# A change to a kernel

A Trainium2 kernel in Tile. Each change is traced through the code before it is run; then its result is given, and at the end why.

## The inputs

From the reference program:

~~~python
kernel_name = 'mk_sandwich_d1_jaxref_r8_52352d'
_drawn_inputs = setup_inputs
def setup_inputs(seed: int=0):
    np.random.seed(seed)
    _w = jnp.asarray
    def _L0_attn_setup():
        import jax, jax.numpy as jnp
        import numpy as np
        import math
        B, T, E = (2, 256, 256)
        G, QPG, D = (4, 4, 128)
        def sinusoidal_pe(t, d, dtype):
            pos = jnp.arange(t, dtype=jnp.float32)[:, None]
            i = jnp.arange(0, d, 2, dtype=jnp.float32)
            inv_freq = jnp.exp(-(jnp.log(10000.0) * i / d))
            ang = pos * inv_freq
            pe = jnp.zeros((t, d), dtype=jnp.float32)
            pe = pe.at[:, 0::2].set(jnp.sin(ang)).at[:, 1::2].set(jnp.cos(ang))
            return pe.astype(dtype)
        key = jax.random.key(seed)
        ks = jax.random.split(key, 6)
        s = lambda fan_in: 1.0 / math.sqrt(fan_in)
        return {'x': jax.random.normal(ks[0], (B, T, E), dtype=jnp.float32), 'wq': jax.random.uniform(ks[1], (E, G * QPG * D), jnp.float32, -s(E), s(E)), 'bq': jax.random.uniform(ks[2], (G * QPG * D,), jnp.float32, -s(E), s(E)), 'wkv': jax.random.uniform(ks[3], (E, 2 * G * D), jnp.float32, -s(E), s(E)), 'bkv': jax.random.uniform(ks[4], (2 * G * D,), jnp.float32, -s(E), s(E)), 'wo': jax.random.uniform(ks[5], (G * QPG * D, E), jnp.float32, -s(G * QPG * D), s(G * QPG * D))}
    _L0_attn_in = _L0_attn_setup()
    def _L0_ffn_setup():
        import jax, jax.numpy as jnp
        import numpy as np
        H = 256
        F = 176
        E = 64
        TOP_K = 6
        CAP = 64
        SCALE = 1.0
        F_SH = 2 * F
        B, S = (1, 256)
        key = jax.random.key(seed)
        ks = jax.random.split(key, 8)
        s = 0.02
        return {'hidden_states': jax.random.normal(ks[0], (B, S, H), jnp.float32), 'gate_w': jax.random.normal(ks[1], (E, H), jnp.float32) * s, 'w_gate': jax.random.normal(ks[2], (E, H, F), jnp.float32) * s, 'w_up': jax.random.normal(ks[3], (E, H, F), jnp.float32) * s, 'w_down': jax.random.normal(ks[4], (E, F, H), jnp.float32) * s, 'sh_gate': jax.random.normal(ks[5], (F_SH, H), jnp.float32) * s, 'sh_up': jax.random.normal(ks[6], (F_SH, H), jnp.float32) * s, 'sh_down': jax.random.normal(ks[7], (H, F_SH), jnp.float32) * s}
    _L0_ffn_in = _L0_ffn_setup()
    _d = {'L0_attn_x': _L0_attn_in['x'], 'L0_attn_wq': _L0_attn_in['wq'], 'L0_attn_bq': _L0_attn_in['bq'], 'L0_attn_wkv': _L0_attn_in['wkv'], 'L0_attn_bkv': _L0_attn_in['bkv'], 'L0_attn_wo': _L0_attn_in['wo'], 'L0_ffn_gate_w': _L0_ffn_in['gate_w'], 'L0_ffn_w_gate': _L0_ffn_in['w_gate'], 'L0_ffn_w_up': _L0_ffn_in['w_up'], 'L0_ffn_w_down': _L0_ffn_in['w_down'], 'L0_ffn_sh_gate': _L0_ffn_in['sh_gate'], 'L0_ffn_sh_up': _L0_ffn_in['sh_up'], 'L0_ffn_sh_down': _L0_ffn_in['sh_down']}
    _x0 = _d['L0_attn_x']
    _d['L0_attn_x'] = jax.random.normal(jax.random.fold_in(jax.random.key(seed), 1), (8, 512, 256), dtype=_x0.dtype)
    del _x0
    return _d
def setup_inputs(seed=0):
    import zlib
    import numpy as np
    out = dict(_drawn_inputs(seed))
    spreads = {}
    factors = {'L0_attn_bq': 2.822,
     'L0_ffn_gate_w': 3.506,
     'L0_ffn_w_gate': 2.861,
     'L0_ffn_w_up': 2.748,
     'L0_ffn_w_down': 2.758}
    for name, (base, spread) in spreads.items():
        noise = np.random.default_rng([zlib.crc32(name.encode()), seed]).standard_normal(out[name].shape)
        drawn = base * np.exp(spread * noise) if base else spread * noise
        out[name] = jnp.asarray(drawn.astype(out[name].dtype))
    for name, factor in factors.items():
        out[name] = (out[name] * factor).astype(out[name].dtype)
    return out
~~~

## The kernel

This version passes the check below. Parts that the changes do not touch are left out, as marked.

~~~python
import itertools
import math
from contextlib import ExitStack
import concourse.bass as bass
import concourse.tile as tile
from concourse import mybir
from concourse._compat import with_exitstack
from concourse.bass import ds, ts
from concourse.masks import make_identity
F32 = mybir.dt.float32
U32 = mybir.dt.uint32
I32 = mybir.dt.int32
# ... lines 13 to 16 left out
P = 128
B, T, E = 8, 512, 256
NT = B * T
NI = T // P
BS = 32
AT = [0, 4, 7, 9]
NB = AT[-1] + 1
NC = E // P
G, QPG, D = 4, 4, 128
NH = G * QPG
NX, F, TOPK, CAP = 64, 176, 6, 64
FC = F // 2
NM = NX // 2
FSH = 2 * F
SH_CHUNKS = [(0, 128), (128, 128), (256, 96)]
EPS = 1e-5
NEG = -3.0e38
BIG = 3.0e38
ROW = E + NX
WARM = 14
# ... lines 37 to 42 stand in the diff
    nc = tc.nc
    PSUM = bass.MemoryType.PSUM
    const = ctx.enter_context(tc.tile_pool(name="const", bufs=1))
# ... lines 46 to 52 stand in the diff
    x1_d = dram.tile([NT, E], F32, tag="x1_d", name="x1_d")
    xg_d = dram.tile([ET_ROWS + 1, ROW], F32, tag="xg_d", name="xg_d")
# ... lines 55 to 60 stand in the diff
    nc.gpsimd.memset(mhalf, -0.5)
    mhalf_abs = const.tile([P, NI], F32, tag="mhalf_abs", name="mhalf_abs")
    nc.gpsimd.memset(mhalf_abs, 0.5)
    def norm_scales(tiles, name):
        n = len(tiles)
        st = small.tile([P, n, 6], F32, tag="st", name=f"st_{name}")
# ... lines 67 to 86 left out
    def rows_of(d, first):
        return d[first : first + T, :].rearrange("(i p) e -> p i e", p=P)
# ... lines 89 to 94 left out
    def transpose_rows(dst, rows, name):
        for c in range(NC):
            pt = ps_s.tile([P, T], F32, tag="s", name=f"pt_{name}_{c}")
            for i in range(NI):
                nc.tensor.transpose(pt[:, ts(i, P)], rows[:, i, ts(c, P)], ident)
            (on_act, on_dve)[c](dst[:, c, :], pt)
    readings = []
    def exchange_rows(dst, rows, blocks, ex):
        for i in range(NI):
            nc.vector.transpose(blocks[:, :, :, i, :].rearrange("p k c t -> p c k t"),
                                rows[:, i, :E].rearrange("p (c k t) -> p c k t", c=NC, t=BS))
        for a in range(NI):
            nc.sync.dma_start(out=ex[:, a, :].rearrange("(k s) f -> s k f", s=BS),
                              in_=blocks[ts(a, BS)].rearrange("s k c i t -> s k (c i t)"))
        readings.append(lambda: nc.sync.dma_start(out=dst().rearrange("p a c i t -> p (a c i t)"),
                                                  in_=ex.rearrange("p a f -> p (a f)")))
    def in_order(xt, c):
        return xt[:, c, :] if len(xt.shape) == 3 else xt[:, :, c, :, :].rearrange("p a i t -> p i a t")
    def as_taken(out, xt):
        return out if len(xt.shape) == 3 else out.rearrange("p (i a t) -> p i a t", i=NI, a=NI)
    with ExitStack() as part:
        def pool(name, bufs):
            return part.enter_context(tc.tile_pool(name=name, bufs=bufs))
        wpool = pool("weights", 1)
        p1 = pool("p1", 1)
        p2 = pool("p2", 2)
        p3 = pool("p3", 2)
        ET = mybir.EngineType
        order = ExitStack()
        order.enter_context(tc.manual_schedule(engines={ET.PE, ET.DVE, ET.Activation, ET.Pool, ET.SP}))
# ... lines 125 to 128 left out
        def load_x(b):
            t = p2.tile([P, NI, E], F32, tag="x", name=f"x_{b}")
            rows = x[ts(b, T), :].rearrange("(i p) e -> p i e", p=P)
# ... lines 132 to 145 left out
        bq_sb = load(bq_t, [D, NH], "bq_sb")
        pe_sb = load(pe_t, [D, T], "pe_sb")
        bv_sb = load(bv.partition_broadcast(P), [P, G * D], "bv_sb")
        wq_sb = [load(wq[:, ts(g, QPG * D)].rearrange("(c p) n -> p c n", p=P), [P, NC, QPG * D], f"wq_sb{g}")
# ... lines 150 to 171 left out
        for odd in range(2):
            nc.gpsimd.memset(offs[ts(odd, CAP), :], float(NT + odd * (ET_ROWS + CAP)))
            nc.gpsimd.iota(own[ts(odd, CAP), :], pattern=[[0, 1]], base=0, channel_multiplier=1,
# ... lines 175 to 181 left out
        places = wpool.tile([P, CAP], F32, tag="places", name="places")
        nc.gpsimd.iota(places, pattern=[[1, CAP]], base=1, channel_multiplier=0,
                       allow_small_or_imprecise_dtypes=True)
        turn = wpool.tile([1, NM], F32, tag="turn", name="turn")
        nc.gpsimd.iota(turn, pattern=[[-1, NM]], base=NM, channel_multiplier=0,
                       allow_small_or_imprecise_dtypes=True)
        def zeros():
# ... lines 189 to 191 left out
            nc.sync.dma_start(out=y_d[ET_ROWS : ET_ROWS + CAP, :], in_=zero[:CAP, :E])
            yield
            for r in range(ET_ROWS + CAP, 2 * (ET_ROWS + CAP), P):
                n = min(P, 2 * (ET_ROWS + CAP) - r)
                nc.sync.dma_start(out=y_d[r : r + n, :], in_=zero[:n, :E])
                yield
        NK = B * NH
        seqs = {}
        live = {}
        po = {}
        def prepare(b):
            s = seqs[b] = {"kt": []}
            def rows():
# ... lines 205 to 207 left out
            def normal():
                mv, rs = s.pop("scales")
# ... lines 210 to 212 left out
            def turn():
                if 0 < b <= EARLY + 1:
                    blocks = p1.tile([P, NI, NC, NI, BS], F32, tag="y", name=f"xb_a{b}")
                    def rows():
                        s["rows"] = p1.tile([P, NI, NC, NI, BS], F32, tag="y", name=f"xr_a{b}")
                        return s["rows"]
                    exchange_rows(rows, s["xn"], blocks, exr_d[0])
                    return
                s["xnt"] = p2.tile([P, NC, T], F32, tag="xnt", name=f"xnt_{b}")
                transpose_rows(s["xnt"], s["xn"], f"a{b}")
            def sort():
                s["xnt"] = p2.tile([P, NC, T], F32, tag="xnt", name=f"xnt_{b}")
# ... lines 225 to 231 stand in the diff
                kt = p2.tile([D, T], F32, tag="kt", name=f"kt_{b}_{g}", bufs=5)
                nc.vector.scalar_tensor_tensor(kt, pk, bk_sb[:, g : g + 1], pe_sb, ALU.add, ALU.add)
                s["kt"].append(kt)
# ... lines 235 to 241 stand in the diff
                nc.vector.tensor_add(s["v"][:, i, :], pv, bv_sb)
            yield rows
            yield scales
            yield normal
            yield turn
            if 0 < b <= EARLY + 1:
                yield sort
            for g in range(G):
                yield lambda g=g: keys(g)
            for i in range(NI):
# ... lines 252 to 264 stand in the diff
            if i == 0:
                l["least"] = small.tile([P, NI], F32, tag="least", name=f"least_{k}")
                l["total"] = small.tile([P, NI], F32, tag="total", name=f"total_{k}")
            psc = ps_s.tile([P, T], F32, tag="s", name=f"psc_{k}_{i}")
            nc.tensor.matmul(psc[:, :w], lhsT=l["qt"][:, ts(i, P)], rhs=seqs[b]["kt"][h // QPG][:, :w],
                             start=True, stop=True)
            e = p2.tile([P, w], F32, tag=f"e{i}", name=f"e_{k}_{i}")
            nc.vector.tensor_tensor_reduce(
                out=e, in0=psc[:, :w], in1=mask[:, T - w :], scale=-1.0 / math.sqrt(D), scalar=BIG,
                op0=ALU.add, op1=ALU.min, accum_out=l["least"][:, i : i + 1])
# ... lines 275 to 277 left out
        def weigh(k):
            l = live[k]
            recip = small.tile([P, NI], F32, tag="recip", name=f"recip_{k}")
            nc.vector.reciprocal(recip, l["total"])
            engine = nc.gpsimd if k < NK - 1 else nc.vector
            for n, e in enumerate(l["e"]):
                engine.tensor_scalar(e, e, recip[:, n : n + 1], 1.0, ALU.mult, ALU.mult)
        def turned(k):
            l = live[k]
            eb = p2.tile([P, NI, NB, BS], F32, tag="eb", name=f"eb_{k}", bufs=1)
            for i in range(NI):
                for js in ([0, 1], [2, 3]):
# ... lines 290 to 294 left out
                    nc.vector.transpose(
                        blocks.rearrange("p c j t -> p j c t"),
                        l["e"][i][:, js[0] * P : (js[-1] + 1) * P].rearrange("p (j c t) -> p j c t", c=NI, t=BS))
            ex = ex_d[k % 2]
            for a in range(NI):
                nc.sync.dma_start(out=ex[:, a, :].rearrange("(c s) f -> s c f", s=BS),
                                  in_=eb[ts(a, BS)].rearrange("s c n t -> s c (n t)"))
            while readings:
                readings.pop()()
            l["et"] = p2.tile([P, NI, NB, BS], F32, tag="et", name=f"et_{k}")
            nc.sync.dma_start(out=l["et"].rearrange("s a n t -> s (a n t)"), in_=ex.rearrange("p a f -> p (a f)"))
        def turned_at_once(k, evictions=(on_act, on_dve) * 2):
            l = live[k]
            l["et"] = p2.tile([P, NI, NB, BS], F32, tag="et", name=f"et_{k}")
            for j in range(NI):
                pt = ps_s.tile([P, NI, NI, BS], F32, tag="s", name=f"pe_{k}_{j}")
                for i in range(j, NI):
                    nc.tensor.transpose(pt[:, i - j, :, :].rearrange("p a t -> p (a t)"), l["e"][i][:, ts(j, P)], ident)
                evictions[j](l["et"][:, :, AT[j] : AT[j] + NI - j, :].rearrange("p a n t -> p n a t"),
                             pt[:, : NI - j, :, :])
# ... lines 315 to 321 stand in the diff
            l["ao"] = p2.tile([D, T], F32, tag="ao", name=f"ao_{k}")
            ao, rows = l["ao"].rearrange("d (i a t) -> d i a t", i=NI, a=NI), pav.rearrange("d a i t -> d i a t")
            if k < NK - 1:
                on_act(ao, rows)
            else:
                on_dve(ao[:, :2], rows[:, :2])
                on_act(ao[:, 2:], rows[:, 2:])
        def project(k):
            b, h = divmod(k, NH)
            if h == 0:
                po[b] = [ps_o.tile([P, 2, E], F32, tag=f"o{n}", name=f"po_{b}_{n}") for n in range(2)]
            ao = live.pop(k)["ao"]
            for i in range(NI):
                nc.tensor.matmul(po[b][i // 2][:, i % 2, :], lhsT=ao[:, ts(i, P)], rhs=wo_sb[:, h, :],
                                 start=h == 0 and i % 2 == 0, stop=h == NH - 1, skip_group_check=True)
        keys = [None]
        def best(dst, src):
            for r in range(0, CAP, 8):
                nc.vector.max(dst[:, r : r + 8], src)
                if r + 8 < CAP:
                    nc.vector.match_replace(out=src, in_to_replace=dst[:, r : r + 8], in_values=src,
                                            imm_value=0.0)
# ... lines 344 to 350 stand in the diff
            nc.vector.tensor_reduce(most, pg, AX.X, ALU.max, negate=True)
            sc = p1.tile([P, NI, NX], F32, tag="sc", name=f"sc_{b}")
            total = small.tile([P, NI], F32, tag="gtotal", name=f"gtotal_{b}")
            for i in range(NI):
                nc.scalar.activation(sc[:, i, :], pg[:, i, :], AF.Exp, bias=most[:, i : i + 1],
                                     accum_out=total[:, i : i + 1])
# ... lines 357 to 360 left out
            left = p1.tile([P, NI, NX], F32, tag="sc", name=f"left_{b}")
# ... lines 362 to 365 left out
            yield
            nc.vector.memset(top[:, :, TOPK:], -1.0)
            for i in range(NI):
                nc.vector.match_replace(out=left[:, i, :], in_to_replace=top[:, i, :],
                                        in_values=xg[:, i, E:ROW], imm_value=-2.0)
            chosen = p1.tile([P, NI, NX], BF16, tag="chosen", name=f"chosen_{b}")
# ... lines 372 to 378 stand in the diff
                        nc.tensor.matmul(pp[:, i, :], lhsT=w, rhs=chosen[:, j, :], start=n == 0,
                                         stop=n == len(terms) - 1)
                base = table["base"]
                at = table["places"] = p1.tile([P, NI, NX], F32, tag="sc", name=f"places_{b}")
                nc.vector.tensor_add(at, pp[:, :NI, :], base.unsqueeze(1).to_broadcast([P, NI, NX]))
                nc.vector.tensor_mul(at, at, chosen)
                if b + 1 < B:
                    table["base"] = p1.tile([P, NX], F32, tag="base", name=f"base_{b + 1}", bufs=2)
                    nc.vector.tensor_add(table["base"], base, pp[:, NI, :])
                nc.sync.dma_start(out=rows_of(lxg_d, b * T - ET_ROWS)[:, :, :ROW], in_=xg)
                nc.sync.dma_start(out=rows_of(lxg_d, b * T - ET_ROWS)[:, :, ROW:], in_=at)
                yield
# ... lines 391 to 397 stand in the diff
            if b == 0:
                keys[0] = p2.tile([P, CAP + T // 2], F32, tag="keys", name="keys_0")
                nc.gpsimd.memset(keys[0][:, :CAP], 0.0)
            now = keys[0]
            nc.vector.scalar_tensor_tensor(now[:, CAP:], keyrow, float(-b * T), pc.rearrange("p j t -> p (j t)"),
                                           ALU.add, ALU.mult)
            keys[0] = p2.tile([P, CAP + T // 2], F32, tag="keys", name=f"keys_{b + 1}")
# ... lines 405 to 411 stand in the diff
            nc.vector.tensor_copy(both[:, CAP:], pm)
            first = p1.tile([NX, CAP], F32, tag="first", name="first")
            yield
# ... lines 415 to 421 stand in the diff
            none = p1.tile([P, NM], F32, tag="none", name="none")
            nc.vector.tensor_scalar(none, pk, 0.0, own, ALU.is_equal, ALU.mult)
            row = p1.tile([P, NM], F32, tag="row", name="row")
            nc.vector.tensor_scalar(row, pk, 0.0, float(ET_ROWS - NT), ALU.is_equal, ALU.mult)
            nc.vector.tensor_sub(row, row, pk)
            idx = p1.tile([P, NM, 2], U32, tag="idx", name="idx")
            nc.vector.tensor_scalar_add(idx[:, :, 0], row, float(NT))
            nc.vector.scalar_tensor_tensor(idx[:, :, 1], row, offs, none, ALU.add, ALU.add)
            table["idx"], table["first"] = idx, first
        def free_slots():
            first, both = table["first"], p1.tile([NX, 2 * CAP], F32, tag="both", name="taken")
            nc.vector.tensor_scalar(both[:, :CAP], first, 0.0, None, ALU.is_gt)
            taken = p1.tile([NX, 1], F32, tag="taken", name="taken_sum")
            nc.vector.tensor_reduce(taken, both[:, :CAP], AX.X, ALU.add)
            nc.vector.tensor_scalar(both[:, CAP:], ident[:NX, :NX], taken, None, ALU.mult)
            onesf = p1.tile([NX, P], F32, tag="onesf", name="onesf")
            nc.vector.memset(onesf, 1.0)
# ... lines 439 to 445 stand in the diff
            nc.vector.tensor_copy(table["base"], pf[:, 0, :])
            any_ = p1.tile([1, NM], F32, tag="any", name="any")
            nc.vector.tensor_reduce(any_, pf[0:1, 1, :].rearrange("o (m k) -> o m k", k=2), AX.X, ALU.max)
            yield
            lst = p1.tile([1, 1 + NM], F32, tag="lst", name="lst")
            nc.vector.tensor_reduce(lst[:, 0:1], any_, AX.X, ALU.add)
            nc.vector.tensor_scalar(lst[:, 0:1], lst[:, 0:1], -1.0, 0.0, ALU.add, ALU.max)
            nc.vector.tensor_mul(any_, any_, turn)
            for r in range(0, NM, 8):
                nc.vector.max(lst[:, 1 + r : 9 + r], any_)
                if r + 8 < NM:
# ... lines 457 to 459 left out
            work = table["work"] = p1.tile([1, 1 + NM], I32, tag="work", name="work")
            nc.vector.tensor_copy(work[:, 0:1], lst[:, 0:1])
            nc.vector.tensor_scalar(lst[:, 1:], lst[:, 1:], -1.0, float(NM), ALU.mult, ALU.add)
            nc.vector.tensor_scalar_min(work[:, 1:], lst[:, 1:], float(NM - 1))
        table, pairs = {}, {}
        def start_pair(m):
            l = pairs[m] = {"m": m}
            l["gx"] = p3.tile([P, ROW], F32, tag="gx", name=f"gx_{m}", bufs=3)
# ... lines 468 to 470 left out
        def load_gate_up(key):
            l, queue = pairs[key], nc.sync if key == "late" else nc.scalar
            m = l["m"]
            l["wgu"] = p3.tile([P, 2, 2, 2, F], F32, name=f"wgu_{key}", **l.get("wgu_at", {"tag": "wgu"}))
            for k, w in enumerate((w_gate, w_up)):
                queue.dma_start(out=l["wgu"][:, :, k, :, :].rearrange("p e c f -> p e (c f)"),
                                in_=w[ds(m * 2, 2)].rearrange("e (p c) f -> p e (c f)", p=P))
        def load_down(key):
            l, queue = pairs[key], nc.sync if key == "late" else nc.scalar
            m = l["m"]
            l["wd"] = p3.tile([FC, 2, 2, E], F32, name=f"wd_{key}", **l.get("wd_at", {"tag": "wd"}))
            queue.dma_start(out=l["wd"].rearrange("p e c h -> p e (c h)"),
                            in_=w_down[ds(m * 2, 2)].rearrange("e (p c) h -> p e (c h)", p=FC))
        def turn_rows(key):
            l = pairs[key]
            pt = ps_s.tile([P, 2, P], F32, tag="s", name=f"ptx_{key}")
            rows = l["gx"][:, :E].rearrange("s (p c) -> s c p", c=2)
            for c in range(2):
                nc.tensor.transpose(pt[:, c, :], rows[:, c, :], ident)
            l["gxt"] = p3.tile([P, 2, P], F32, tag="gxt", name=f"gxt_{key}")
            on_dve(l["gxt"], pt)
            l["gw"] = p3.tile([P, 2], F32, tag="gw", name=f"gw_{key}", bufs=4)
# ... lines 493 to 499 stand in the diff
                                     rhs=l["wgu"][:, e, :, c, :], start=c == 0, stop=c == 1)
            l["hid"] = p3.tile([P, F], F32, tag="xhid", name=f"hid_{key}")
            nc.scalar.activation(l["hid"], pgu[:, 0, :], AF.Tanh, scale=0.5)
            l["pgu"] = pgu
        def gate_up_hidden(key):
            l = pairs[key]
            pgu = l.pop("pgu")
            nc.vector.scalar_tensor_tensor(l["hid"], l["hid"], 1.0, pgu[:, 0, :], ALU.add, ALU.mult)
            nc.vector.scalar_tensor_tensor(l["hid"], l["hid"], 0.5, pgu[:, 1, :], ALU.mult, ALU.mult)
        def turn_hidden(key):
            l = pairs[key]
            pt = ps_s.tile([P, 2, P], F32, tag="s", name=f"pth_{key}")
            cols = l["hid"].rearrange("s (p c) -> s c p", c=2)
            for c in range(2):
                nc.tensor.transpose(pt[:FC, c, :], cols[:, c, :], ident)
            l["ht"] = p3.tile([FC, 2, P], F32, tag="ht", name=f"ht_{key}")
# ... lines 516 to 522 stand in the diff
                                     rhs=l["wd"][:, e, c, :], start=c == 0, stop=c == 1)
            dd = l["dd"] = p3.tile([P, E], F32, tag="dd", name=f"dd_{key}", bufs=3)
            if key == "late":
                on_act(dd, pd)
                return
            for e in range(2):
                rows = slice(e * CAP, (e + 1) * CAP)
                nc.scalar.mul(dd[rows, :], pd[rows, :], l["gw"][rows, e : e + 1])
        def scatter(m):
            nc.gpsimd.indirect_dma_start(
                out=y_d[:, :], out_offset=bass.IndirectOffsetOnAxis(ap=table["idx"][:, m, 1:2], axis=0),
                in_=pairs.pop(m)["dd"], in_offset=None, compute_op=ALU.add)
        def marks(m, scores, places_, name, pool, tag):
            at = small.tile([P, 2, NI, 2], F32, tag="at", name=f"at_{name}")
            for n, t in enumerate((places_, scores)):
                nc.vector.tensor_copy(at[:, n, :, :], t[:, :, ds(m * 2, 2)])
            t = pool.tile([P, 2, NI, 2, CAP], F32, tag=tag, name=f"marks_{name}")
            shape = [P, NI, 2, CAP]
            nc.vector.tensor_tensor(t[:, 0], at[:, 0].unsqueeze(3).to_broadcast(shape),
                                    places.unsqueeze(1).unsqueeze(1).to_broadcast(shape), ALU.is_equal)
            nc.vector.tensor_tensor(t[:, 1], t[:, 0], at[:, 1].unsqueeze(3).to_broadcast(shape), ALU.mult)
            return t[:, 0].rearrange("p i e c -> p i (e c)"), t[:, 1].rearrange("p i e c -> p i (e c)")
        def gather(key, parts):
            pt = ps_s.tile([P, 2, P], F32, tag="s", name=f"ptx_{key}")
            terms = [(xg[:, i, :E].rearrange("s (p c) -> s c p", c=2), mark[:, i, :])
                     for xg, mark in parts for i in range(NI)]
            for c in range(2):
                for n, (rows, mark) in enumerate(terms):
                    nc.tensor.matmul(pt[:, c, :], lhsT=rows[:, c, :], rhs=mark, start=n == 0, stop=n == len(terms) - 1)
            gxt = pairs[key]["gxt"] = p3.tile([P, 2, P], F32, tag="gxt", name=f"gxt_{key}")
            on_dve(gxt, pt)
        def turn_scores(marked, name, pool, tag, bufs=None):
            pt = ps_s.tile([P, T], F32, tag="s", name=f"pgt_{name}")
            for i in range(NI):
                nc.tensor.transpose(pt[:, ts(i, P)], marked[:, i, :], ident)
            gt = pool.tile([P, T], F32, tag=tag, name=f"gt_{name}", bufs=bufs)
            on_act(gt, pt)
            return gt
        def experts():
# ... lines 562 to 564 left out
            for m in range(NM + 5):
                if m < NM:
                    start_pair(m)
                for behind_, step in ((5, down), (3, gate_up), (4, turn_hidden), (1, load_gate_up), (3, load_down)):
                    if 0 <= m - behind_ < NM:
                        step(m - behind_)
                yield
                if 0 <= m - 3 < NM:
                    gate_up_hidden(m - 3)
                if 0 <= m - 5 < NM:
                    scatter(m - 5)
                if 0 <= m - 2 < NM:
# ... lines 577 to 579 left out
                if m == NM + 4:
# ... lines 581 to 595 left out
        def finish(b, tags):
            ys = [q.tile([P, NI, E], F32, tag=tag, name=f"y{n}_{b}") for n, (q, tag) in enumerate(tags[:2])]
            for k in range(2):
                nc.scalar.dma_start(out=ys[k], in_=rows_of(y_d, k * (ET_ROWS + CAP) + b * T))
# ... lines 600 to 611 left out
        def shared(b, xt2, l, banks="mmmmmm"):
            hid = p1.tile([P, len(SH_CHUNKS), T], F32, tag="hid", name=f"hid_{b}")
            banks, todo = iter(banks), {}
            def part(py, n):
                fw = SH_CHUNKS[n][1]
                for i in range(NI):
                    nc.tensor.matmul(py[i // 2][:, i % 2, :], lhsT=hid[:fw, n, ts(i, P)], rhs=sd_sb[:fw, n, :],
                                     start=n == 2 and i % 2 == 0, stop=False, skip_group_check=True)
            def late(py):
                l["y"] = p1.tile([P, NI, E], F32, tag="y", name=f"y_{b}")
                for i in range(NI):
                    nc.tensor.matmul(py[i // 2][:, i % 2, :], lhsT=l["gt"][:, ts(i, P)], rhs=l["dd"], start=False,
                                     stop=True, skip_group_check=True)
                    if i % 2:
                        on_act(l["y"][:, i - 1 : i + 1, :], py[i // 2])
                nc.sync.dma_start(out=rows_of(ly_d, b * T - ET_ROWS), in_=l["y"])
            l |= {"late": late, "part": part, "hidden": lambda n: todo.pop(n)()}
            for n, (f0, fw) in reversed(list(enumerate(SH_CHUNKS))):
                mw = min(P, fw + NX // 2)
# ... lines 631 to 637 stand in the diff
                    pgu.append(pp)
                if fw < P:
                    l["lg"] = p1.tile([NX, T], F32, tag="y", name=f"lg_{b}")
                    on_act(l["lg"][: NX // 2, :], pgu[0][fw:, :])
                    on_act(l["lg"][NX // 2 :, :], pgu[1][fw:, :])
                gs = (p2.tile([P, T], F32, tag="qt", name=f"gs_{b}_{n}") if b == B - 2 and n == 0 else
                      p2.tile([P, T], F32, tag="gs", name=f"gs_{b}_{n}", bufs=1))
                nc.scalar.activation(gs[:fw, :], pgu[0][:fw, :], AF.Tanh, scale=0.5)
                def hidden(n=n, fw=fw, gs=gs, pgu=pgu):
                    nc.vector.scalar_tensor_tensor(gs[:fw, :], gs[:fw, :], 1.0, pgu[0][:fw, :], ALU.add, ALU.mult)
                    nc.vector.scalar_tensor_tensor(hid[:fw, n, :], gs[:fw, :], 0.5, pgu[1][:fw, :], ALU.mult, ALU.mult)
                todo[n] = hidden
                yield
                if b != B - 2 or n == 2:
                    todo.pop(n)()
                    yield
            if b >= B - 2:
                return
            def products(i, py, first, last):
                for n, (f0, fw) in enumerate(SH_CHUNKS):
                    nc.tensor.matmul(py, lhsT=hid[:fw, n, ts(i, P)], rhs=sd_sb[:fw, n, :], start=first and n == 0,
# ... lines 659 to 665 stand in the diff
                    if b >= EARLY:
                        nc.tensor.matmul(py[:, k, :], lhsT=l["gt"][:, ts(i, P)], rhs=l["dd"], start=False, stop=True,
                                         skip_group_check=True)
                on_act(y[:, ts(n, 2), :], py)
            yield
            nc.sync.dma_start(out=rows_of(y_d, b * T) if b < EARLY else rows_of(ly_d, b * T - ET_ROWS), in_=y)
            yield
        def feed_forward(b):
            xt, sums = seqs[b]["x"], po.pop(b)
            l = {}
            def copies():
                l["o"] = p1.tile([P, NI, E], F32, tag="xn", name=f"o_{b}")
                for n in range(2):
                    nc.scalar.copy(l["o"][:, ts(n, 2), :], sums[n])
            def scales(src, name):
                l["scales"] = norm_scales(tiles_of(src), f"{name}{b}")
            def residual_sums():
                mv, rs = l.pop("scales")
# ... lines 684 to 689 left out
            def rows():
                mv, rs = l.pop("scales")
# ... lines 692 to 694 left out
            def turn():
                if b < EARLY - 1:
                    l["xt2"] = p1.tile([P, NI, NC, NI, BS], F32, tag="xt2", name=f"xt2_{b}")
                    blocks = p1.tile([P, NI, NC, NI, BS], F32, tag="xn", name=f"xb_f{b}")
# ... lines 699 to 708 left out
            def go(which, n=1):
                return lambda: [next(l[which]) for _ in range(n)]
            steps = {
                "2D": copies, "3M": lambda: scales(l["o"], "o"), "4A": residual_sums,
                "5M": lambda: scales(xt, "f"), "5B": store, "6A": rows,
                "6M": turn, "7A": shared_gate, "7B": go("f"), "8A": gate,
                "8D": go("r"), "9D": go("r"),
# ... lines 716 to 718 left out
            if b < EARLY:
                steps |= {"10A": go("r"), "10D": go("r", 2),
# ... lines 721 to 745 left out
        def last_part(before, spare):
# ... lines 747 to 796 left out
            py = l["py"] = [ps_o.tile([P, 2, E], F32, tag=f"o{n}", name=f"py_{b}_{n}") for n in range(2)]
# ... lines 798 to 807 left out
                nc.tensor.matmul(py[i // 2][:, i % 2, :], lhsT=gt[:, ts(i, P)], rhs=pairs["late"]["dd"],
                                 start=False, stop=True, skip_group_check=True)
            return py, xt
        def last_output(py, x1):
# ... lines 812 to 816 left out
            for i in range(NI):
                nc.vector.bn_stats(st[:, i, :], py[i // 2][:, i % 2, :])
# ... lines 819 to 826 left out
            y = p2.tile([P, NI, E], F32, tag="xnt", name=f"y_{b}")
            for i in range(2):
                nc.vector.tensor_scalar(y[:, i, :], py[0][:, i, :], mv[:, i, 0:1], None, ALU.subtract)
            for i in range(2, NI):
                nc.scalar.activation(y[:, i, :], py[1][:, i - 2, :], AF.Identity, bias=down[:, i : i + 1])
            rs = small.tile([P, NI], F32, tag="rs", name=f"rs_y{b}")
            nc.vector.reciprocal(rs, root)
            for i in range(NI):
                nc.vector.scalar_tensor_tensor(x1[:, i, :], y[:, i, :], rs[:, i : i + 1], x1[:, i, :], ALU.mult, ALU.add)
                if i % 2:
                    nc.sync.dma_start(out=rows_of(out, b * T)[:, i - 1 : i + 1, :], in_=x1[:, i - 1 : i + 1, :])
        EARLY_TAGS = [(p3, "wgu"), (p3, "wd")]
        def finish_early():
            rows = [finish(b, EARLY_TAGS + [[(p1, "xn"), (p2, "xnt")][b % 2]]) for b in range(EARLY)]
            yield
            for t in range(4 * EARLY + 4):
                for b in range(EARLY):
                    if 0 <= t - 4 * b < 8:
                        next(rows[b])
                yield
        units = list(prepare(0))
        rest = {"0B": units[9:10], "0D": units[10:11], "1B": units[11:12], "1D": units[5:6], "2B": units[6:7],
# ... lines 849 to 857 left out
        FIRST_FREE = (EARLY + 1) * NH + 6
        def side(s, place):
            behind.pop(f"{s}{place}", lambda: None)()
            if not b:
                for u in rest.get(f"{s}{place}", ()):
                    u()
# ... lines 864 to 869 stand in the diff
                ahead = prepare(b + 1)
                readings.append(next(ahead))
            if 0 <= k - 1 < NK - 2:
                turned(k - 1)
            if twice and not finishing:
# ... lines 875 to 880 stand in the diff
            weigh(k)
            side(s, "A")
            if 3 <= k < NK - 1:
                project(k - 3)
            side(s, "B")
            if active and not finishing:
# ... lines 887 to 894 stand in the diff
            if b <= EARLY and s == 8:
# ... lines 896 to 905 stand in the diff
                table["m"] = nc.values_load(work[0:1, 1:2], (ET.DVE, ET.SP), min_val=0, max_val=NM - 1)
                pairs["late"] = {"m": table["m"], "wgu_at": {"tag": "wgu_late", "bufs": 1},
                                 "wd_at": {"tag": "wd_late", "bufs": 1}}
                load_gate_up("late")
            if k == FIRST_FREE + 2:
                load_down("late")
            if s == 2 and b:
                behind = feed_forward(b - 1)
            side(s, "D")
            if s == 6 and b == EARLY + 1:
                ahead = prepare(b + 1)
            for _ in range((0, 0, 0, 0, 0, 0, 1, 0, 1, 1, 2, 1, 1, 1, 2, 1)[s] if b == EARLY + 1 else 0 if b > EARLY else
                           (0, 0, 0, 0, 0, 0, 0, 1, 0, 0, 1, 1, 2, 1, 2, 2)[s]):
                next(ahead)()
            twice = active and k > EARLY * NH + NH
            if twice and not finishing:
                next(routed, None)
            if finishing and k < NK - 1:
# ... lines 924 to 926 left out
        mix(NK - 2)
        project(NK - 3)
        project(NK - 2)
        turned_at_once(NK - 1)
        mix(NK - 1)
        project(NK - 1)
        sums, *last = last_part(behind, routed)
        order.close()
        with tc.For_i(0, table["rest"], 1) as n:
            m = nc.values_load(table["work"][0:1, ds(n + 2, 1)], (ET.DVE, ET.SP), min_val=0, max_val=NM - 1)
            pairs["late"] = {"m": m}
            load_gate_up("late")
            load_down("late")
            parts, gts = [], []
            for b in range(EARLY, B):
                q, tag = [(p1, "hid"), (p2, "v"), (p2, "v")][b - EARLY]
                xg = q.tile([P, NI, LROW], F32, tag=tag, name=f"rest_xg_{b}")
                nc.sync.dma_start(out=xg, in_=rows_of(lxg_d, b * T - ET_ROWS))
                q, tag = [(p1, "y"), (p2, "x"), (p1, "xt2")][b - EARLY]
                mark, marked = marks(m, xg[:, :, E:ROW], xg[:, :, ROW:], f"rest_{b}", q, tag)
                parts.append((xg, mark))
                gts.append(turn_scores(marked, f"rest_{b}", p2, "kt", 5))
            gather("late", parts)
            gate_up("late")
            gate_up_hidden("late")
            turn_hidden("late")
            down("late")
            for i in range(NI):
                nc.tensor.matmul(sums[i // 2][:, i % 2, :], lhsT=gts[-1][:, ts(i, P)], rhs=pairs["late"]["dd"],
                                 start=False, stop=True, skip_group_check=True)
            for b in range(EARLY, B - 1):
# ... lines 958 to 964 stand in the diff
                for _ in output(b, y, residual(b, p1, "xn")):
                    pass
        with tc.manual_schedule(engines={ET.PE, ET.DVE, ET.Activation, ET.Pool, ET.SP}):
            last_output(sums, *last)
def _positions():
    import numpy as np
    f = np.float32
    inv = np.exp(-(np.log(f(10000.0)) * np.arange(0, D, 2, dtype=f) / f(D))).astype(f)
    ang = np.arange(T, dtype=f)[:, None] * inv
    pe = np.zeros((T, D), f)
    pe[:, 0::2], pe[:, 1::2] = np.sin(ang), np.cos(ang)
    return pe.T
def kernel(**inputs):
# ... lines 978 to 981 left out
    bkv = a["L0_attn_bkv"].reshape(G, 2, D)
    ins = {
        "x": a["L0_attn_x"].reshape(NT, E),
        "wq": a["L0_attn_wq"],
        "bq_t": a["L0_attn_bq"].reshape(NH, D).T,
        "wkv": a["L0_attn_wkv"],
        "bk_t": bkv[:, 0].T,
        "bv": bkv[:, 1].reshape(G * D),
# ... lines 990 to 1001 left out
    for name, v in ins.items():
        v = np.ascontiguousarray(v)
        arrays[f"in_{name}"] = v
        args.append(nc.dram_tensor(f"in_{name}", v.shape, mybir.dt.from_np(v.dtype), kind="ExternalInput").ap())
# ... lines 1006 to 1010 left out
~~~

## The check

Each version is built for the chip and then run in the instruction-level simulator with its race detector on. The run must end, and the outputs must be finite and agree with the reference within bounds. A version can fail by a data race, a semaphore race, a deadlock, NaN or inf, wrong values, a read of memory that it has not written, or a refusal by the build. The simulator fills memory that was never written with NaN and refuses most reads of bytes that still belong to an earlier tile. Tile gives a tile its slot at its first write; tiles of one tag take their slots in the order in which the code first writes them, while other ready work may be reordered; a deadlock over slots is found when the kernel is built.

## Change 1, to the kernel above

~~~diff
--- before.py
+++ after.py
@@ -37,6 +37,8 @@
 EARLY = 5
 ET_ROWS = EARLY * T
 LROW = ROW + NX
+TH = T // 2
+PAIR_FROM, PAIR_TO = QPG, (EARLY + 1) * NH
 @with_exitstack
 def sandwich_kernel(ctx, tc, x, wq, bq_t, wkv, bk_t, bv, wo, gate_wt, w_gate, w_up, w_down,
                     sh_gate_t, sh_up_t, sh_down_t, pe_t, out):
@@ -46,7 +48,8 @@
     dram = ctx.enter_context(tc.tile_pool(name="dram", bufs=1, space=bass.MemoryType.DRAM))
     small = ctx.enter_context(tc.tile_pool(name="small", bufs=4))
     ps_s = ctx.enter_context(tc.tile_pool(name="ps_s", bufs=3, space=PSUM))
-    ps_m = ctx.enter_context(tc.tile_pool(name="ps_m", bufs=3, space=PSUM))
+    ps_m = ctx.enter_context(tc.tile_pool(name="ps_m", bufs=2, space=PSUM))
+    ps_b = ctx.enter_context(tc.tile_pool(name="ps_b", bufs=1, space=PSUM))
     ps_o = ctx.enter_context(tc.tile_pool(name="ps_o", bufs=1, space=PSUM))
     ex_d = [dram.tile([P, NI, NB * BS], F32, tag=f"ex{n}_d", name=f"ex{n}_d") for n in range(2)]
     exr_d = [dram.tile([P, NI, NC * NI * BS], F32, tag=f"exr{n}_d", name=f"exr{n}_d") for n in range(2)]
@@ -55,6 +58,12 @@
     y_d = dram.tile([2 * (ET_ROWS + CAP), E], F32, tag="y_d", name="y_d")
     lxg_d = dram.tile([NT - ET_ROWS, LROW], F32, tag="lxg_d", name="lxg_d")
     ly_d = dram.tile([NT - ET_ROWS, E], F32, tag="ly_d", name="ly_d")
+    banks = {"late": False, "count": 0}
+    def bank(shape, name):
+        banks["count"] += 1
+        if banks["late"] and banks["count"] % 3 == 0:
+            return ps_b.tile(shape, F32, tag="b", name=name)
+        return ps_m.tile(shape, F32, tag="m", name=name)
     ident = const.tile([P, P], F32, tag="ident", name="ident")
     make_identity(nc, ident)
     mhalf = const.tile([P, NI], F32, tag="mhalf", name="mhalf")
@@ -225,7 +234,7 @@
                 for c in range(NC):
                     nc.gpsimd.tensor_copy(as_taken(s["xnt"][:, c, :], s["rows"]), in_order(s["rows"], c))
             def keys(g):
-                pk = ps_m.tile([P, T], F32, tag="m", name=f"pk_{b}_{g}")
+                pk = bank([P, T], f"pk_{b}_{g}")
                 for c in range(NC):
                     nc.tensor.matmul(pk, lhsT=wkv_sb[:, c, g, 0, :], rhs=s["xnt"][:, c, :],
                                      start=c == 0, stop=c == NC - 1)
@@ -235,7 +244,7 @@
             def values(i):
                 if i == 0:
                     s["v"] = p2.tile([P, NI, G * D], F32, tag="v", name=f"v_{b}")
-                pv = ps_m.tile([P, G * D], F32, tag="m", name=f"pv_{b}_{i}")
+                pv = bank([P, G * D], f"pv_{b}_{i}")
                 for c in range(NC):
                     nc.tensor.matmul(pv, lhsT=s["xnt"][:, c, ts(i, P)], rhs=wkv_sb[:, c, :, 1, :],
                                      start=c == 0, stop=c == NC - 1)
@@ -252,13 +261,87 @@
                 yield lambda i=i: values(i)
         def queries(k):
             b, h = divmod(k, NH)
-            pq = ps_m.tile([P, T], F32, tag="m", name=f"pq_{k}")
+            pq = bank([P, T], f"pq_{k}")
             for c in range(NC):
                 nc.tensor.matmul(pq, lhsT=wq_sb[h // QPG][:, c, ts(h % QPG, D)], rhs=seqs[b]["xnt"][:, c, :],
                                  start=c == 0, stop=c == NC - 1)
             qt = p2.tile([D, T], F32, tag="qt", name=f"qt_{k}")
             nc.vector.scalar_tensor_tensor(qt, pq, bq_sb[:, h : h + 1], pe_sb, ALU.add, ALU.add)
             live[k] = {"qt": qt, "e": []}
+        joined = {}
+        def join_heads(g):
+            tag, more = (("wd", {}), ("wgu", {}), ("wgu", {}), ("wgu_late", {"bufs": 1}))[g]
+            t = p3.tile([P, 4, 2, D], F32, tag=tag, name=f"heads_{g}", **more)
+            w = wq_sb[g].rearrange("p c (n k d) -> p c k n d", k=2, d=D)
+            nc.gpsimd.tensor_add(t[:, 0], w[:, 0, 1], w[:, 1, 1])
+            nc.gpsimd.tensor_sub(t[:, 1], t[:, 0], w[:, 0, 0])
+            nc.gpsimd.tensor_sub(t[:, 2], w[:, 0, 0], w[:, 0, 1])
+            nc.gpsimd.tensor_sub(t[:, 3], w[:, 1, 0], t[:, 1])
+            joined[g] = t
+        def join_rows(b):
+            xnt = seqs[b]["xnt"].rearrange("p c (u t) -> p c u t", u=2)
+            if "rows" not in joined:
+                joined["rows"] = p3.tile([P, 4, TH], F32, tag="wd", name="rows_joined")
+            t = joined["rows"]
+            nc.gpsimd.tensor_sub(t[:, 0], xnt[:, 0, 1], xnt[:, 0, 0])
+            nc.gpsimd.tensor_sub(t[:, 1], xnt[:, 1, 1], t[:, 0])
+            nc.gpsimd.tensor_sub(t[:, 2], xnt[:, 1, 1], xnt[:, 0, 1])
+            nc.gpsimd.tensor_sub(t[:, 3], xnt[:, 1, 0], t[:, 1])
+        asked = {}
+        def factors(k):
+            b, h = divmod(k, NH)
+            g, n = h // QPG, h % QPG // 2
+            raw = wq_sb[g].rearrange("p c (n k d) -> p c k n d", k=2, d=D)
+            x = seqs[b]["xnt"].rearrange("p c (u t) -> p c u t", u=2)
+            t = joined["rows"]
+            return {1: (raw[:, 0, 0, n], x[:, 0, 0]), 2: (raw[:, 1, 0, n], x[:, 1, 0]),
+                    3: (joined[g][:, 3, n], x[:, 1, 1]), 4: (raw[:, 1, 1, n], t[:, 3]),
+                    5: (joined[g][:, 0, n], t[:, 0]), 6: (joined[g][:, 1, n], t[:, 1]),
+                    7: (joined[g][:, 2, n], t[:, 2])}
+        def product(out, factor, first=False, last=False):
+            nc.tensor.matmul(out, lhsT=factor[0], rhs=factor[1], start=first, stop=last, skip_group_check=True)
+        def ask(k):
+            f = factors(k)
+            h = k % NH
+            if not k % 4:
+                both = p3.tile([D, 2, T], F32, tag="wd_late", name=f"qt_{k}", bufs=1)
+                qt = [both[:, n] for n in range(2)]
+            else:
+                qt = [p2.tile([D, T], F32, tag="qt", name=f"qt_{k + n}") for n in range(2)]
+            for n in range(2):
+                live[k + n] = {"qt": qt[n], "e": []}
+            l = asked[k] = {"f": f}
+            front = bank([P, 2, TH], f"pq_{k}")
+            l["back"] = back = ps_b.tile([P, 2, TH], F32, tag="b", name=f"pq_{k + 1}")
+            product(front[:, 0], f[1], first=True)
+            product(front[:, 1], f[2], last=True)
+            product(back[:, 0], f[6], first=True)
+            product(back[:, 1], f[7])
+            l["r"] = r = [p3.tile([D, TH], F32, tag=tag, name=f"{tag}_{k}") for tag in ("gxt", "ht")]
+            for u in range(2):
+                nc.vector.tensor_add(r[u], front[:, 0], pe_sb[:, ts(u, TH)])
+            nc.vector.scalar_tensor_tensor(qt[0][:, :TH], front[:, 1], bq_sb[:, h : h + 1], r[0], ALU.add, ALU.add)
+            nc.vector.tensor_add(r[0], back[:, 0], r[0])
+        def ask_fifth(k):
+            l = asked[k]
+            product(l["back"][:, 0], l["f"][5])
+        def answer(k):
+            l, h = asked[k], k % NH
+            back, r = l["back"], l["r"]
+            nc.vector.tensor_add(r[1], back[:, 0], r[1])
+            nc.vector.scalar_tensor_tensor(live[k + 1]["qt"][:, TH:], back[:, 1], bq_sb[:, h + 1 : h + 2], r[1],
+                                           ALU.add, ALU.add)
+        def ask_rest(k):
+            l, h = asked.pop(k), k % NH
+            back, r = l["back"], l["r"]
+            product(back[:, 1], l["f"][4], last=True)
+            third = ps_s.tile([P, TH], F32, tag="s", name=f"third_{k}")
+            product(third, l["f"][3], first=True, last=True)
+            nc.vector.scalar_tensor_tensor(live[k + 1]["qt"][:, :TH], back[:, 1], bq_sb[:, h + 1 : h + 2], r[0],
+                                           ALU.add, ALU.add)
+            nc.vector.scalar_tensor_tensor(live[k]["qt"][:, TH:], third, bq_sb[:, h : h + 1], r[1], ALU.add, ALU.add)
+        def in_pairs(k):
+            return k % 2 == 0 and PAIR_FROM <= k < PAIR_TO
         def scores(k, i):
             b, h = divmod(k, NH)
             w, l = (i + 1) * P, live[k]
@@ -315,7 +398,7 @@
         def mix(k):
             b, h = divmod(k, NH)
             l, g = live[k], h // QPG
-            pav = ps_m.tile([P, NI, NI, BS], F32, tag="m", name=f"pav_{k}")
+            pav = bank([P, NI, NI, BS], f"pav_{k}")
             for j in range(NI):
                 nc.tensor.matmul(pav[:, :, j:, :], lhsT=seqs[b]["v"][:, j, ts(g, D)],
                                  rhs=l["et"][:, :, AT[j] : AT[j] + NI - j, :], start=j == 0, stop=j == NI - 1)
@@ -344,7 +427,7 @@
                 yield
         def route(b, xg, l):
             lg = l.pop("lg")
-            pg = ps_m.tile([P, NI, NX], F32, tag="m", name=f"pg_{b}")
+            pg = bank([P, NI, NX], f"pg_{b}")
             for i in range(NI):
                 nc.tensor.transpose(pg[:, i, :], lg[:, ts(i, P)], ident[:NX, :NX])
             most = small.tile([P, NI], F32, tag="most", name=f"most_{b}")
@@ -372,7 +455,7 @@
             nc.vector.tensor_scalar(chosen, left, 0.0, None, ALU.is_lt)
             if b >= EARLY:
                 yield
-                pp = ps_m.tile([P, NI + 1, NX], F32, tag="m", name=f"pp_{b}")
+                pp = bank([P, NI + 1, NX], f"pp_{b}")
                 for i in range(NI + 1):
                     terms = [(ones, j) for j in range(i)] + [(upto, i)] * (i < NI)
                     for n, (w, j) in enumerate(terms):
@@ -391,7 +474,7 @@
                 return
             nc.sync.dma_start(out=rows_of(xg_d, b * T), in_=xg[:, :, :ROW])
             yield
-            pc = ps_m.tile([P, 2, P], F32, tag="m", name=f"pc_{b}")
+            pc = bank([P, 2, P], f"pc_{b}")
             for j in range(NI):
                 nc.tensor.matmul(pc[ts(j // 2, NX), j % 2, :], lhsT=chosen[:, j, :], rhs=identb,
                                  start=True, stop=True)
@@ -405,7 +488,7 @@
             yield
             yield from best(keys[0][:, :CAP], now)
         def tables():
-            pm = ps_m.tile([NX, CAP], F32, tag="m", name="pm")
+            pm = bank([NX, CAP], "pm")
             nc.tensor.matmul(pm, lhsT=ident[:, NX:], rhs=keys[0][:, :CAP], start=True, stop=True)
             both = p1.tile([NX, 2 * CAP], F32, tag="both", name="both")
             nc.vector.tensor_copy(both[:, :CAP], keys[0][:NX, :CAP])
@@ -415,7 +498,7 @@
             for n, _ in enumerate(best(first, both)):
                 if n % 2:
                     yield
-            pk = ps_m.tile([P, NM], F32, tag="m", name="pslot")
+            pk = bank([P, NM], "pslot")
             cols = ident[:NX, :NX].rearrange("p (m k) -> p k m", k=2)
             for odd in range(2):
                 nc.tensor.matmul(pk[ts(odd, CAP), :], lhsT=first, rhs=cols[:, odd, :], start=True, stop=True)
@@ -439,7 +522,7 @@
             room = p1.tile([NX, 1], F32, tag="room", name="room")
             nc.vector.tensor_scalar(room, first[:, CAP - 1 :], 0.0, None, ALU.is_equal)
             yield
-            pf = ps_m.tile([P, 2, NX], F32, tag="m", name="pfree")
+            pf = bank([P, 2, NX], "pfree")
             nc.tensor.matmul(pf[:, 0, :], lhsT=onesf, rhs=both[:, CAP:], start=True, stop=True)
             nc.tensor.matmul(pf[0:1, 1, :], lhsT=room, rhs=ident[:NX, :NX], start=True, stop=True)
             table["base"] = p1.tile([P, NX], F32, tag="base", name=f"base_{EARLY}", bufs=2)
@@ -493,7 +576,7 @@
             nc.vector.tensor_copy(l["gw"], l["gx"][:, E + 2 * key : E + 2 * key + 2])
         def gate_up(key):
             l = pairs[key]
-            pgu = ps_m.tile([P, 2, F], F32, tag="m", name=f"pgu_{key}")
+            pgu = bank([P, 2, F], f"pgu_{key}")
             for c in range(2):
                 for e in range(2):
                     nc.tensor.matmul(pgu[ts(e, CAP)], lhsT=l["gxt"][:, c, ts(e, CAP)],
@@ -516,7 +599,7 @@
             on_dve(l["ht"], pt[:FC])
         def down(key):
             l = pairs[key]
-            pd = ps_m.tile([P, E], F32, tag="m", name=f"pd_{key}")
+            pd = bank([P, E], f"pd_{key}")
             for c in range(2):
                 for e in range(2):
                     nc.tensor.matmul(pd[ts(e, CAP), :], lhsT=l["ht"][:, c, ts(e, CAP)],
@@ -631,7 +714,8 @@
                 pgu = []
                 for w_sb, name in ((sg_sb, "psg"), (su_sb, "psu")):
                     tag = next(banks)
-                    pp = {"m": ps_m, "s": ps_s}[tag].tile([P, T], F32, tag=tag, name=f"{name}_{b}_{n}")
+                    pp = (bank([P, T], f"{name}_{b}_{n}") if tag == "m" else
+                          ps_s.tile([P, T], F32, tag=tag, name=f"{name}_{b}_{n}"))
                     for c in range(NC):
                         nc.tensor.matmul(as_taken(pp[:mw, :], xt2), lhsT=w_sb[:, c, ds(f0, mw)], rhs=in_order(xt2, c),
                                          start=c == 0, stop=c == NC - 1)
@@ -659,7 +743,7 @@
                                      stop=last and n == len(SH_CHUNKS) - 1, skip_group_check=True)
             y = l["y"] = p1.tile([P, NI, E], F32, tag="y", name=f"y_{b}")
             for n in range(2):
-                py = ps_m.tile([P, 2, E], F32, tag="m", name=f"py_{b}_{n}")
+                py = bank([P, 2, E], f"py_{b}_{n}")
                 for k in range(2):
                     i = 2 * n + k
                     products(i, py[:, k, :], k == 0, b < EARLY)
@@ -864,6 +948,8 @@
         for k in range(NK):
             b, s = divmod(k, NH)
             active = k >= EARLY * NH + 14
+            if in_pairs(k + 1):
+                answer(k + 1)
             scores(k, 0)
             scores(k, 1)
             if s == 6 and b <= EARLY:
@@ -875,6 +961,9 @@
                 next(routed, None)
             scores(k, 2)
             scores(k, 3)
+            if in_pairs(k + 1):
+                ask_rest(k + 1)
+                banks["late"] = k + 1 == PAIR_TO - 2
             if k == NK - 1:
                 project(k - 3)
                 turned_at_once(k - 1, (on_dve,) * NI)
@@ -887,8 +976,10 @@
                 next(routed, None)
             if s == 9 and b <= EARLY + 1:
                 next(ahead)()
-            if k + 1 < NK:
+            if k + 1 < PAIR_FROM or PAIR_TO <= k + 1 < NK:
                 queries(k + 1)
+            if in_pairs(k + 2):
+                ask(k + 2)
             if finishing:
                 next(routed, None)
             side(s, "M")
@@ -896,10 +987,16 @@
                 next(ahead)()
             if k >= 2:
                 mix(k - 2)
+            if in_pairs(k + 2):
+                ask_fifth(k + 2)
             if active and not finishing:
                 next(routed, None)
             if k < NH + 7:
                 next(zeroing, None)
+            if k in (0, 3, 6, 9):
+                join_heads((k // 3 + 1) % G)
+            if k == 0 or s == 13 and b < EARLY:
+                join_rows(b + 1 if k else 0)
             if k == FIRST_FREE:
                 work = table["work"]
                 table["rest"] = nc.values_load(work[0:1, 0:1], min_val=0, max_val=NM - 1)
@@ -958,7 +1055,7 @@
                 y = p2.tile([P, NI, E], F32, tag="xnt", name=f"rest_y_{b}")
                 nc.sync.dma_start(out=y, in_=rows_of(ly_d, b * T - ET_ROWS))
                 for i in range(NI):
-                    py = ps_m.tile([P, E], F32, tag="m", name=f"rest_py_{b}_{i}")
+                    py = bank([P, E], f"rest_py_{b}_{i}")
                     nc.tensor.matmul(py, lhsT=gts[b - EARLY][:, ts(i, P)], rhs=pairs["late"]["dd"], start=True, stop=True)
                     nc.vector.tensor_add(y[:, i, :], y[:, i, :], py)
                 nc.sync.dma_start(out=rows_of(ly_d, b * T - ET_ROWS), in_=y)
~~~

### Trace

1. Hunks in order.
- Constants TH=256, PAIR_FROM=4, PAIR_TO=96.
- PSUM: `ps_m` goes from 3 slots to 2; new `ps_b` has one slot.
- `bank()` picks `ps_m`, or `ps_b` on every third call once `banks["late"]` is set.
- pk, pv, pq, pav, pg, pp, pc, pm, pslot, pfree, pgu, pd, shared pp, py and rest_py all move to `bank()`.
- New `join_heads`, `join_rows`, `factors`, `product`, `ask`, `ask_fifth`, `answer`, `ask_rest`. They use p3 tags wd, wgu, wgu_late, wd_late, gxt, ht, p2 tag qt, and PSUM tags m, b, s.
- Main loop: calls to these, and `queries(k+1)` only outside 4..95.

2. PSUM total: ps_s 3, ps_m 2, ps_b 1, ps_o tags o0 and o1 at one each. That is 8 of 8 banks. The largest `bank()` shape is 512 fp32, 2 KiB, one bank.

3. Algebra. Write A[k][c]=w[:,c,k] and B[c][u]=x[:,c,u]. The view `"p c (n k d) -> p c k n d"` makes n=2, k=2, d=128 out of 512.
- Heads: t0=A21+A22=S1, t1=S1-A11=S2, t2=A11-A21=S3, t3=A12-S2=S4.
- Rows: t0=B12-B11=T1, t1=B22-T1=T2, t2=B22-B12=T3, t3=B21-T2, which is the negative of the usual T4.
- Products: P1=A11B11, P2=A12B21, P3=S4B22, P4=A22(B21-T2), P5=S1T1, P6=S2T2, P7=S3T3.

4. Sums.
- `ask`: r0=P1+pe0, r1=P1+pe1; qt0[:TH]=P2+bias+r0=C11. Then r0 becomes P1+P6+pe0.
- `ask_fifth`: back[:,0]=P6+P5. `answer`: r1=P1+P6+P5+pe1, and qt1[TH:]=P7+bias+r1=C22.
- `ask_rest`: back[:,1]=P7+P4, qt1[:TH]=C21 with the sign already turned; qt0[TH:]=P3+bias+r1=C12.
All four quarters are written with the right head bias (h, h+1) and the right half of pe.

5. Do the accumulate bits agree? `product(front[:, 0], f[1], first=True)` clears the whole bank's bits, so P2 in the other columns overwrites, and so does P7 behind P6. P5 and P4 find their bits set and add. The Trainium skill's PSUM page describes exactly this: the first flag once per bank, later groups on disjoint columns. No start comes between, because `back` is the only tile in its slot while live. The missing `stop` has no effect on hardware by that page, and `skip_group_check=True` stands on each product.

6. PE and DVE in one bank: P5 writes back[:,0] after DVE read it for r0; P4 writes back[:,1] after `answer` read it. These are dependencies on one tile, tracked at bank level. Nothing there is unordered.

7. Operands. Each DVE instruction has one PSUM input; the others are SBUF at partition 0. GpSimd touches only SBUF, each core on its own partitions. Matmul free size is 256 and lhsT is [128,128].

8. Loop trips.
- k=0: `join_heads(1)`, `join_rows(0)`. k=1: `queries(2)`. k=2: `queries(3)`, since 3<4, then `ask(4)` needs joined[1], present, and `ask_fifth(4)`.
- k=3: `answer(4)`, `ask_rest(4)`; `queries(4)` is skipped; `join_heads(2)`. k=4 scores head 4 with all of qt written.
- k=6: `ask(8)`, g=2, joined at 3. k=10: `ask(12)`, g=3, joined at 6. k=14: `ask(16)`, g=0, joined at 9.
- k=92: `ask(94)`. k=93: `ask_rest(94)`, late becomes True. k=94 asks nothing. k=95: `queries(96)`. No head is missed or made twice.

9. Does `join_rows(b+1)` at s=13 overwrite rows still wanted, or read an xnt not yet made? The last pair of b is 16b+14, whose `ask_rest` runs at s=13, above `join_rows` in the body; the next ask is at s=14. For the next sequence the steps are rows (6), scales (7), normal (8), turn (9), sort (10), so xnt is complete by s=10. For b=5 rows are made at k=77. Both directions hold.

10. SBUF slots.
- wd: rows_joined at k=0, heads_0 at k=9, two slots, 4 KiB each like [.,2,2,256]. wgu: heads_1 and heads_2, 4 KiB in 5.5 KiB slots. wgu_late: heads_3. Last uses are at or before k=93; `active` begins at 94 and the late loads at 102.
- wd_late: pair 4 written from k=2, scored at 4 and 5; pair 8 written at k=6. qt: pair 6 at k=4, after scores(3); pair 10 at k=8 after scores(7); queries(96) at k=95 after scores(94).
- gxt and ht hold 256 fp32 each and two slots; one pair uses one of each at a time.
Setup lines 125-171 and `zeros` lines 189-191 are left out, so an early user of these p3 tags cannot be excluded.

11. `ps_b` before k=94: `back` for pair k is allocated at k-2 and last read at k-1; the next is allocated at k. `banks["late"]` is False throughout, so nothing else takes the slot. `shared` shadows the name `banks` locally, but `bank()` closes over the outer dictionary.

12. Can two `ps_m` slots deadlock before k=94? `shared` holds two banks (psg, psu) across a yield until `hidden` reads them. If a query fell between, PE would block and later scores could never feed DVE. The printed places are "7A" `shared_gate` then "7B" `go("f")`; only `project` sits between, and it uses ps_o. The places of the other chunks are left out. The gate's pg, the pc tile, py, pk and pv are read in the same step that writes them. `front` is read inside `ask`; `third` uses ps_s after the four scores.

13. After k=93 the choice m, m, b is a rotation over three banks. Expert pgu is held over one yield, with queries and mix in a typical gap: two allocations, taking the other two. With pgu in `ps_b`, a gap with three allocations would block on the held slot; the unseen places of `feed_forward` and `last_part` decide that, and no printed gap shows it.

14. Numbers: seven products with fp32 pre-additions raise rounding slightly over plain fp32. A near-tie in routing could shift, but normalised rows and small weights keep the extra error near fp32 rounding.

15. Weighing: algebra, flags, loop bounds and tag lifetimes all close. The riskiest new access is P4 accumulating into back[:,1] after `answer` has read it, closed by the tile's own dependency and by `first=True` on P6 only. What remains is deadlock over the narrowed `ps_m`, possible only through lines left out. The forecast is a pass.

Verdict before the run: it passes the check (chance of passing: 77 in 100).

### Result

The version passed the check. It also gave the right result on a Trainium2 chip.

## Why change 1 passed

A near version deadlocked:

~~~text
DeadlockException: Deadlock detected!
Tile qt_5_393 (needed by I-416, InstTensorScalarPtr from kernel.py::332) is waiting for a slot of tag 'qt' of pool 'p2' (bufs=2); all of that tag's slots are held by qt_3_390, qt_4_392.
Tile psc_3_3_447 (needed by I-448, InstMatmult from kernel.py::352) is waiting for a slot of tag 's' of pool 'ps_s' (bufs=3); all of that tag's slots are held by psc_3_0_419, psc_3_1_424, psc_3_2_442.
If the tiles on a line above must be live at the same time, raise bufs= for their tag or give some of them another tag.
  line 1104, in kernel: with tile.TileContext(nc) as tc:
~~~

From that version to this one:

~~~diff
--- before.py
+++ after.py
@@ -304,5 +304,5 @@
             f = factors(k)
             h = k % NH
-            if k % 4:
+            if not k % 4:
                 both = p3.tile([D, 2, T], F32, tag="wd_late", name=f"qt_{k}", bufs=1)
                 qt = [both[:, n] for n in range(2)]
~~~

The tightest place is who holds a `qt` slot when `answer` runs. Tag `qt` of `p2` has two slots. At k=2 `queries(3)` writes qt_3, then `ask(4)` writes qt_4. Where pair 4 uses the `qt` tag, the odd head's tile is separate and is first written in `answer(4)`, by the DVE, at the top of k=3 and before `scores(3, 0)`. Tile gives the slot at that first write.

In the near version `if k % 4:` sends pair 4 to the `qt` tag. The message shows qt_5 waiting while qt_3 and qt_4 hold both slots. qt_3 is free only after the four score matmuls of k=3. The fourth, into psc_3_3, needs one of three `ps_s` slots, held by psc_3_0, psc_3_1 and psc_3_2. Their DVE reader, `tensor_tensor_reduce`, stands behind I-416 in DVE order, so the circle closes.

Here `if not k % 4:` puts pair 4 in `wd_late`. Pair 6 is the first in `qt`: `ask(6)` comes at k=4 and `answer(6)` at k=5, after `scores(3, 3)`. Pairs then alternate. `wd_late` has one slot: pair 8 takes it at k=6, after heads 4 and 5 are scored. Pair 94 falls in `qt`, and `queries(96)` at k=95 follows the scores of head 94.

The trace in hindsight. Step 10 decided it, by placing pair 4 in wd_late and pair 6 in qt "at k=4, after scores(3)". It did not follow the odd tile's first write in `answer`, ahead of the scores, which is what the near version hung on. Step 10 is false in "the late loads at 102": FIRST_FREE is (5+1)*16+6 = 102 for `load_gate_up("late")`, but `load_down("late")` comes at 104. The closing survives, since wd_late is last read at k=93. Step 11 is false in saying that `banks["late"]` is False throughout before k=94: it turns True within k=93, right after `ask_rest(94)`, so a later `bank()` call of that trip may already take `ps_b`. This does no harm, since the last accesses to `back` are written before the flag changes and no later pair needs the slot. Steps 10, 12 and 13 rested in part on left-out lines. The pass settles their open doubts about early users of the p3 tags, two `ps_m` slots under `shared`, and the later rotation. It also settles step 14's rounding doubt for the tested inputs.

To carry over. When a change makes tiles for two heads ahead in a tag with two slots, find each tile's first write in its engine's order and check that the slot it needs is released by work not queued behind that write, above all at the first trip, where the old scheme hands over to the new.
